# A change to a kernel

A Trainium2 kernel in raw Bass. Each change is traced through the code before it is run; then its result is given, and at the end why.

## The inputs

From the reference program:

~~~python
kernel_name = 'mk_conv_preact_d1_conv_nchw256_20b66c'
_drawn_inputs = setup_inputs
def setup_inputs(seed: int = 0):
    np.random.seed(seed)
    _w = jnp.asarray
    def _rec_inputs():
        import jax
        import jax.numpy as jnp
        _gk = jax.random.key(seed)
        x = -2.928e-05 + 0.1 * jax.random.normal(jax.random.fold_in(_gk, 1), (4, 256, 64, 64), jnp.float32)
        return x
    x = _rec_inputs()
    def _L0_conv_setup():
        import jax, jax.numpy as jnp
        import numpy as np
        B, C, H, W = (4, 256, 64, 64)
        CI = C // 2
        EPS = 1e-05
        key = jax.random.key(seed)
        ks = jax.random.split(key, 3)
        return {'x': jax.random.normal(ks[0], (B, C, H, W), dtype=jnp.float32) * 0.1, 'g_w': jax.random.normal(ks[1], (CI, C), dtype=jnp.float32) * 0.05, 'g_b': jnp.zeros((CI,), dtype=jnp.float32), 'W_w': jax.random.normal(ks[2], (C, CI), dtype=jnp.float32) * 0.05, 'W_b': jnp.zeros((C,), dtype=jnp.float32), 'gamma': jnp.ones((C,), dtype=jnp.float32), 'beta': jnp.zeros((C,), dtype=jnp.float32)}
    _L0_conv_all = _L0_conv_setup()
    _L0_conv_in = {k: v for k, v in _L0_conv_all.items() if k in ('g_w', 'g_b', 'W_w', 'W_b', 'gamma', 'beta', )}
    del _L0_conv_all
    return {
        "x": x,
        "L0_conv_g_w": _L0_conv_in["g_w"],
        "L0_conv_g_b": _L0_conv_in["g_b"],
        "L0_conv_W_w": _L0_conv_in["W_w"],
        "L0_conv_W_b": _L0_conv_in["W_b"],
        "L0_conv_gamma": _L0_conv_in["gamma"],
        "L0_conv_beta": _L0_conv_in["beta"],
    }
def setup_inputs(seed=0):
    import zlib
    import numpy as np
    out = dict(_drawn_inputs(seed))
    spreads = {'L0_conv_g_b': (0.0, 0.1),
     'L0_conv_W_b': (0.0, 0.1),
     'L0_conv_gamma': (1.0, 0.2),
     'L0_conv_beta': (0.0, 0.1)}
    factors = {}
    for name, (base, spread) in spreads.items():
        noise = np.random.default_rng([zlib.crc32(name.encode()), seed]).standard_normal(out[name].shape)
        drawn = base * np.exp(spread * noise) if base else spread * noise
        out[name] = jnp.asarray(drawn.astype(out[name].dtype))
    for name, factor in factors.items():
        out[name] = (out[name] * factor).astype(out[name].dtype)
    return out
~~~

## The kernel

This version passes the check below. Parts that the changes do not touch are left out, as marked.

~~~python
from contextlib import ExitStack
import concourse.bass as bass
from concourse import mybir
F32 = mybir.dt.float32
F32R = mybir.dt.float32r
ALU = mybir.AluOpType
ACT = mybir.ActivationFunctionType
AX = mybir.AxisListType
P = 128
B, C, N = 4, 256, 4096
CI = 128
K = C // P
W = 512
NB = N // W
T = W // P
TPB = NB * T
TILES = NB * TPB
GROUP = 8
GN_EPS, BN_EPS = 1e-5, 1e-5
SLOTS = 9
X_SLOT = 4
LBUFS = 1
HIS, LOS = 3, 2
LAG = 2
HEAD = 12
def pair(i, j):
    return i * NB - i * (i + 1) // 2 + (j - i - 1)
PAIRS = NB * (NB - 1) // 2
CHUNKS = [(j, c) for j in range(NB) for c in range(j, NB)]
CHUNK_NO = {jc: u for u, jc in enumerate(CHUNKS)}
SLOT = [0, 4, 1, 5, 6, 7, 2, 3,
# ... lines 32 to 38 left out
BEFORE = {u: max((v for v in range(u) if SLOT[v] == SLOT[u]), default=None) for u in range(len(CHUNKS))}
PRODUCTS_FROM = {j: (j - 1) * TPB for j in range(1, NB)} | {6: 5 * TPB - 8, 7: 5 * TPB + 8}
PRODUCTS = [(j, c, t) for j, c in CHUNKS for t in range(T)]
PRODUCT_NO = {jct: s for s, jct in enumerate(PRODUCTS)}
NPROD = len(PRODUCTS)
def turned_self(j, c):
    return c == j and 0 < j < NB - 1
def plan_tiles(j):
    first = j + 1 if turned_self(j, j) else j
    nr, nl = T * (NB - first), T * j
    if j == NB - 1:
        at = [0.04 * q for q in range(nr)]
    elif j == NB - 2:
        at = [0, 0.9, 0.95, 1]
    else:
# ... lines 54 to 59 left out
ORDER = [plan_tiles(j) for j in range(NB)]
def tile(p):
    j, i = divmod(p, TPB)
    c, r = ORDER[j][i]
    return j, c, r, c < j or turned_self(j, c)
LEFT = [p for p in range(TILES) if tile(p)[3]]
NLEFT = len(LEFT)
RIGHT = [p for p in range(TILES) if not tile(p)[3]]
LEFT_NO = {p: w for w, p in enumerate(LEFT)}
RIGHT_NO = {p: n for n, p in enumerate(RIGHT)}
LAST_LEFT = {max(p for p in LEFT if p // TPB == j): j for j in range(1, NB)}
LEFT_OF = {j: [w for w, p in enumerate(LEFT) if p // TPB == j] for j in range(1, NB)}
FULL = range(1, NB)
SPLIT = [p for p in range(TILES) if not (tile(p)[3] and p // TPB in FULL)]
SPLIT_NO = {p: n for n, p in enumerate(SPLIT)}
NSPLIT = len(SPLIT)
assert NSPLIT % LOS == 0
HI_BUF = [n % HIS for n in range(NSPLIT)]
HI_BEFORE = [max(q for q in range(n - 2 * HIS, n) if HI_BUF[q % NSPLIT] == HI_BUF[n]) for n in range(NSPLIT)]
def split_tile(n):
    return SPLIT[n % NSPLIT] + n // NSPLIT * TILES
def add_step(w):
    return max(LEFT[w] - 1, LEFT[w] // TPB * TPB)
ADDS_AT = [[w for w in range(NLEFT) if add_step(w) == p] for p in range(TILES)]
def left_done(v):
    return LEFT[max(v, LEFT_OF[LEFT[v] // TPB][2])] + 1
IN_PSUM = [p for p in range(TILES) if not tile(p)[3]]
PSUM_NO = {p: n for n, p in enumerate(IN_PSUM)}
def last_use(u):
    j, c = CHUNKS[u]
    return j * TPB + ORDER[j].index((c, T - 1))
def plan_products():
    at = {}
    for j in range(1, NB):
        n = T * (NB - j)
        steps = range(PRODUCTS_FROM[j], PRODUCTS_FROM[j] + (25 if j < 6 else 2 * n))
        where = [s for s in steps if not tile(s)[3]]
        more = [s for s in steps if tile(s)[3]]
        lack = n - len(where)
        if lack > 0:
            where = sorted(where + [more[q * len(more) // lack] if more else steps[-1] for q in range(lack)])
        made = [0, 0]
        for q in range(n):
            c, t = j + q // T, q % T
            u = CHUNK_NO[j, c]
            step = where[q * len(where) // n]
            if BEFORE[u] is not None:
                step = max(step, last_use(BEFORE[u]) + 1 + (t // 2 if j == 1 else t))
            if j == NB - 1:
                step = max(step, max(s for x, s in at.items() if x[0] == j - 1) + 3)
            at[j, c, t] = min(max(step, made[-1], made[-2] + 1), j * TPB - 1)
            made.append(at[j, c, t])
    return at
PRODUCT_STEP = plan_products()
PRODUCTS_AT = [[x for x in PRODUCTS if PRODUCT_STEP.get(x) == s] for s in range(TILES)]
TAKE_STEP = {x: max(s, min(s + 1, x[0] * TPB - 3)) for x, s in PRODUCT_STEP.items()}
TAKES_AT = [[x for x in PRODUCTS if TAKE_STEP.get(x) == s] for s in range(TILES)]
COLS_STEP = {j: max(TAKE_STEP[x] for x in PRODUCTS if x[0] == j) for j in range(1, NB)}
MERGE_STEP = {j: COLS_STEP[j] + (1 if j > 1 else 0) for j in range(1, NB)}
ROWS_STEP = {j: max(MERGE_STEP[j] + 1, LEFT[LEFT_OF[j - 1][-1]] - 5 if j > 5 else 0) for j in range(1, NB)}
COLS_OF = {s: j for j, s in COLS_STEP.items()}
MERGE_OF = {s: j for j, s in MERGE_STEP.items()}
ROWS_OF = {s: j for j, s in ROWS_STEP.items()}
FIRST_EXP = -5
def plan_exps():
    at = {}
    for j, c in CHUNKS:
        if turned_self(j, c):
            continue
        merged = MERGE_STEP[j] + 2 if j else 0
        for t in range(T):
            step = j * TPB + ORDER[j].index((c, 0)) - 7 + t
            at[j, c, t] = max(step, min(merged, j * TPB - LAG - 1)) if j else max(step, FIRST_EXP)
    return at
EXP_STEP = plan_exps()
assert all(s < j * TPB - LAG for j, s in MERGE_STEP.items())
EXPS_AT = {s: [x for x in PRODUCTS if EXP_STEP.get(x) == s] for s in range(FIRST_EXP, TILES)}
EXP_NO = {x: n for n, x in enumerate(x for s in range(FIRST_EXP, TILES) for x in EXPS_AT[s])}
NEXP = len(EXP_NO)
LAST_EXP = {j: max(EXP_NO[x] for x in EXP_NO if x[0] == j) for j in range(NB)}
SPILLS = {k: [u for u, (j, c) in enumerate(CHUNKS) if c > j and SLOT[u] == k] for k in range(SLOTS)}
LAST_IN_SLOT = {k: max(u for u in range(len(CHUNKS)) if SLOT[u] == k) for k in range(SLOTS)}
assert LEFT_NO[last_use(LAST_IN_SLOT[X_SLOT])] >= LEFT_OF[NB - 4][2]
X_STEP = [last_use(LAST_IN_SLOT[X_SLOT + c // 2]) + 1 + c % 2 for c in range(NB)]
STATS_STEP = [max(X_STEP[c] + 6, X_STEP[-1] + c - 4) for c in range(NB)]
GROUP_AT = STATS_STEP[-1] + 2
AVERAGE_AT = {GROUP_AT + 1: 0, GROUP_AT + 3: 1}
GROUP_STAGE = {GROUP_AT: 0, GROUP_AT + 2: 1, GROUP_AT + 4: 2, GROUP_AT + 5: 3}
XN_STEP = [GROUP_AT + 7 + 4 * c for c in range(NB)]
XN_OF = {s: c for c, s in enumerate(XN_STEP)}
STATS_OF = {s: c for c, s in enumerate(STATS_STEP)}
NEXT_AT, NEXT_TO = XN_STEP[0] + 5, TILES - 11
NEXT_PRODUCTS = {NEXT_AT + q * (NEXT_TO - NEXT_AT) // (T * NB - 1): x for q, x in enumerate(PRODUCTS[:T * NB])}
assert XN_STEP[0] > max(PRODUCT_STEP.values()) + 1 and len(NEXT_PRODUCTS) == T * NB and len(STATS_OF) == NB
assert max(NEXT_PRODUCTS) + 1 < TILES + FIRST_EXP
INVERT_AT, TAKE_AT, SCALE_AT, WY_AT = 0, 1, 2, (5, 9)
LATE = [1] * NB
G_AT = {T * (c - 1) - 2 + h: (c, h) for c in range(2, NB) for h in range(2)}
NEXT_G = range(2)
NEXT_G_AT = {TILES - 16 + 4 * c + h: (c, h) for c in NEXT_G for h in range(2)}
assert all(s > p for s, (c, h) in NEXT_G_AT.items() for p in range(TILES) if tile(p)[1] <= c)
SPARE_ROWS = [(h, c) for c in range(NB - 1) for h in range(2)]
SPARE_FROM = {c: max(p for p in SPLIT if tile(p)[1] == c) + 1 for c in range(NB - 1)}
SPARE_TO = {c: min([s for s, own in NEXT_G_AT.items() if own[0] == c], default=TILES + 2) for c in range(NB - 1)}
NBUFS = LBUFS + len(SPARE_ROWS)
LEAD = 12
# ... lines 166 to 169 left out
    buf, before, step = [], [], []
# ... lines 171 to 184 left out
LEFT_BUF, LEFT_BEFORE, LOAD_STEP = plan_buffers()
LOADS = {k: [w for w in range(NLEFT) if LEFT_BUF[w] == k] for k in range(NBUFS)}
assert all(EXP_STEP[tile(LEFT[w])[1], tile(LEFT[w])[0], 0] < LEFT[LEFT_BEFORE[w]] - LAG
           for w in range(NLEFT) if LEFT_BEFORE[w] is not None)
SPARE_LAST = {c: max(w for w in range(NLEFT) if LEFT_BUF[w] is not None and LEFT_BUF[w] >= LBUFS
                     and SPARE_ROWS[LEFT_BUF[w] - LBUFS][1] == c) for c in NEXT_G}
SLOT_USE = [last_use(LAST_IN_SLOT[k]) for k in range(SLOTS)]
SPILLS_AT = {}
# ... lines 193 to 195 left out
MAXROW_AT = {min(max(ROWS_STEP[j] + 2, LEFT[LEFT_OF[j - 1][-1]] - 1 if j > 1 else 0), LEFT[LEFT_OF[j][0]] - LAG - 1): j
             for j in range(1, NB)}
AHEAD = {s: min(w for w, p in enumerate(LEFT) if p > s + 6) for s in range(GROUP_AT + 2, max(NEXT_G_AT) + 1)}
FQ = 4
FW = N // FQ
FC = FW // W
PIECES = [(b, q) for b in range(B) for q in range(FQ)]
FIN_AT = {X_STEP[-1] + 2 + 3 * q: (True, 2, q) for q in range(FQ)}
LAST_PRODUCT = max(max(PRODUCT_STEP.values()), SLOT_USE[0], SLOT_USE[1])
FIN_ORDER = [(True, q // FQ, q % FQ) for q in range(2 * FQ)] + [(False, q // FQ, q % FQ) for q in range(2 * FQ)]
# ... lines 206 to 208 left out
def plan_shared(more):
    order = []
    for s in list(range(HEAD, TILES)) + list(range(HEAD)):
        jj, i = divmod(s, TPB)
        body = s >= HEAD
        if body and 0 < jj < NB - 1 and i == TPB - 1:
            order.append((0, "sum", jj, 0))
        if not body and i == INVERT_AT:
            order.append((0, "sum", NB - 1, 0))
        if i == INVERT_AT + 1:
            order.append((0, "inv", jj - 1 if body else NB - 1, 0))
        if s in G_AT and (body or more):
            order.append((int(not body), "g", *G_AT[s]))
        if more and s in NEXT_G_AT:
            order.append((1, "g", *NEXT_G_AT[s]))
        if i in WY_AT:
            order.append((0, "wy", jj - 1 if body else NB - 1, WY_AT.index(i)))
        if body and s in COLS_OF:
            order.append((0, "cols", COLS_OF[s], 0))
        if body and s in ROWS_OF:
            order.append((0, "rows", ROWS_OF[s], 0))
        if more and s in AVERAGE_AT:
            order.append((1, "gn", 0, AVERAGE_AT[s]))
    return order
SHARED = {more: plan_shared(more) for more in (False, True)}
LAST_HEAD_G = G_AT[max(s for s in G_AT if s < HEAD)]
def nonlocal_block(nc, x, wg, bg, ww, vec, out):
    spill = nc.dram_tensor("spill", [PAIRS, P, T, W], F32, kind="Internal").ap()
    yd = nc.dram_tensor("yd", [B, CI, N], F32, kind="Internal").ap()
    xd = x.rearrange("b (k p) n -> b p k n", p=P)
    outd = out.rearrange("b (k p) n -> b p k n", p=P)
    with ExitStack() as ctx:
        def sb(name, shape, dt=F32):
            return ctx.enter_context(nc.sbuf_tensor(name, shape, dt))
        def psum(name, shape):
            return ctx.enter_context(nc.psum_tensor(name, shape, F32))
        def sem(name):
            return ctx.enter_context(nc.semaphore(name))
        with ExitStack() as scope:
            def scoped(name, shape):
                return scope.enter_context(nc.sbuf_tensor(name, shape, F32R))
            xh = scoped("xh", [P, K, N])
            xl = scoped("xl", [P, K, N])
            gh = scoped("gh", [P, NB, T, CI])
            gl = scoped("gl", [P, NB, T, CI])
        fx_a = sb("fx_a", [P, K, N])
        fx_b = sb("fx_b", [P, K, N])
# ... lines 256 to 259 left out
        def xraw(c):
            return xs[:, K * c:K * (c + 1), :]
        def fx(b, k, q):
            if b == 2:
                return xs[:, K * FC * q + k:K * FC * (q + 1):K, :]
            return (fx_a, fx_b, None, fx_a)[b][:, k, q * FW:(q + 1) * FW].rearrange("p (a w) -> p a w", w=W)
        fy = [ring[:, 0:2, :, :].rearrange("p s t w -> p (s t w)"),
              ring[:, 2:4, :, :].rearrange("p s t w -> p (s t w)"),
              fy_c, fy_d]
        wraw = ring[:, 0, 0, 0:K * CI].rearrange("p (k c) -> p k c", k=K)
        colmax = sb("colmax", [P, NB - 1, W])
        gf = sb("gf", [P, NB, T, CI])
        lbuf = sb("lbuf", [P, LBUFS, W])
        phi = sb("phi", [P, HIS, W], F32R)
# ... lines 274 to 278 left out
        gavg = sb("gavg", [P, P])
        wgs = sb("wgs", [P, K, 2 * CI], F32R)
        wgh, wgl = wgs[:, :, 0:CI], wgs[:, :, CI:2 * CI]
        wwt = sb("wwt", [P, C])
        bgc = sb("bgc", [P, 2])
# ... lines 284 to 305 left out
        yps = bank[:, 4:6, :]
        lacc = bank[:, 6, :]
        sps = bank[:, 7, :]
        consts_in = sem("consts_in")
        consts_made = sem("consts_made")
# ... lines 311 to 324 left out
        g_made = sem("g_made")
        g_added = sem("g_added")
        gh_made = sem("gh_made")
        gl_made = sem("gl_made")
# ... lines 329 to 372 left out
        def spill_count(n, u):
            mine = SPILLS[SLOT[u]]
            return n * (16 * len(mine)) + 16 * (mine.index(u) + 1)
        def left_at(w):
            j, c, row, _ = tile(LEFT[w])
            if turned_self(j, c):
                return ring[:, SLOT[CHUNK_NO[j, c]], row, :]
            k = LEFT_BUF[w]
            if k < LBUFS:
                return lbuf[:, k, :]
            h, row = SPARE_ROWS[k - LBUFS]
            return (fy_c, fy_d)[h][:, row * W:(row + 1) * W]
        def whole(p):
            return pps[:, PSUM_NO[p] % 2, :] if p in PSUM_NO else left_at(LEFT_NO[p])
        @block.sync
        def _(sp):
            def load_x(n, c):
                cols = slice(c * W, (c + 1) * W)
                sp.dma_start(xraw(c), xd[bass.ds(n, 1), :, :, cols].rearrange("b p k n -> p (b k) n")
                             ).then_inc(x_in[c], 16)
            def send(n, u):
                sp.wait_ge(f_taken, n * NPROD + PRODUCT_NO[(*CHUNKS[u], T - 1)] + 1)
                sp.dma_start(spill[pair(*CHUNKS[u])], ring[:, SLOT[u], :, :]).then_inc(spilled[SLOT[u]], 16)
            def load_left(b, w):
                j, i, r, _ = tile(LEFT[w])
                v = LEFT_BEFORE[w]
                if v is not None:
                    sp.wait_ge(tile_used, b * TILES + left_done(v))
                elif LEFT_BUF[w] < LBUFS:
                    sp.wait_ge(spilled[SLOT[CHUNK_NO[i, j]]], spill_count(b, CHUNK_NO[i, j]))
                else:
                    sp.wait_ge(tile_used, b * TILES + LOAD_STEP[w])
                sp.dma_start(left_at(w), spill[pair(i, j), :, r, :]).then_inc(loaded[LEFT_BUF[w]], 16)
            def store_y(b, j):
                sp.wait_ge(y_made, b * NB + j + 1)
                sp.dma_start(yd[bass.ds(b, 1), :, j * W:(j + 1) * W].rearrange("b p w -> p (b w)"), yn[:, :]
                             ).then_inc(y_stored, 16)
            def load_final(is_x, b, q):
                cols = slice(q * FW, (q + 1) * FW)
                if is_x:
                    for k in range(K):
                        sp.dma_start(fx(b, k, q), xd[b, :, k, cols].rearrange("p (a w) -> p a w", w=W)
                                     ).then_inc(fin_x[b] if b < B - 1 else fin_x_last[q], 16)
                else:
                    sp.dma_start(fy[b][:, cols], yd[b, :, cols]).then_inc(fin_y[b], 16)
            def step(b, s, more, tail=False):
                for c in range(NB):
                    if more and X_STEP[c] == s:
                        sp.wait_ge(tile_used, b * TILES + s)
                        load_x(b + 1, c)
                for w in range(NLEFT):
                    if LOAD_STEP[w] == s:
                        load_left(b, w)
                for u in SPILLS_AT.get(s, []):
                    send(b, u)
                if more and s - 1 in NEXT_PRODUCTS:
                    j, c, t = NEXT_PRODUCTS[s - 1]
                    if c > j and t == T - 1:
                        send(b + 1, CHUNK_NO[j, c])
                j, i = divmod(s, TPB)
                if j >= 1 and i == SCALE_AT + LATE[j - 1] + 1:
                    store_y(b, j - 1)
                if tail and s == SCALE_AT + LATE[NB - 1] + 1:
                    store_y(b - 1, NB - 1)
                if not more and s in FIN_AT:
                    is_x, n, q = FIN_AT[s]
                    if q == 0:
                        use = {(True, 2): SLOT_USE[4:8], (False, 0): SLOT_USE[0:2], (False, 1): SLOT_USE[2:4]}
                        if (is_x, n) in use:
                            sp.wait_ge(tile_used, b * TILES + max(use[is_x, n]) + 1)
                            sp.wait_ge(left_added, b * NLEFT + LEFT_OF[NB - 4 if is_x else NB - 2][-1] + 1)
                        if is_x and n == 0:
                            sp.wait_ge(f_made, B * NPROD)
                        if not is_x and n == 0:
                            sp.wait_ge(y_stored, (B - 1) * (16 * NB))
                    load_final(is_x, n, q)
# ... lines 449 to 484 left out
        def _(pool):
            def rstd(n):
                pool.wait_ge(gn_var, n + 1)
                nc.gpsimd.tensor_tensor(gst[:, 3, :], gst[:, 2, :], neghalf[:, :], ALU.pow).then_inc(gn_rstd, 1)
            def make_xl(n, c):
                cols = slice(c * W, (c + 1) * W)
                pool.wait_ge(xh_made, n * NB + c + 1)
                nc.gpsimd.tensor_tensor(xl[:, :, cols], xraw(c), xh[:, :, cols].bitcast(F32),
                                        ALU.subtract).then_inc(xl_made, 1)
            def make_gl(b, c):
                pool.wait_ge(gh_made, b * NB + c + 1)
                nc.gpsimd.tensor_tensor(gl[:, c, :, :], gf[:, c, :, :], gh[:, c, :, :].bitcast(F32), ALU.subtract).then_inc(gl_made, 1)
            def image(b, more):
                for c in range(len(NEXT_G), NB):
                    make_gl(b, c)
                for w in range(NLEFT):
# ... lines 501 to 509 left out
                    if w == LEFT_OF[j][0]:
                        pool.wait_ge(maxrow_made, b * (NB - 1) + j)
                    if LEFT_BUF[w] is not None:
                        mine = LOADS[LEFT_BUF[w]]
                        pool.wait_ge(loaded[LEFT_BUF[w]], b * (16 * len(mine)) + 16 * (mine.index(w) + 1))
# ... lines 515 to 530 left out
            for c in range(NB):
                make_xl(0, c)
            for c in NEXT_G:
                make_gl(0, c)
            with pool.Fori(0, B - 1) as b:
# ... lines 536 to 540 left out
        def _(act):
            def make_xh(n, c, first=False):
                cols = slice(c * W, (c + 1) * W)
                act.wait_ge(gnp_made, n + 1)
                for k in range(K):
                    last = nc.scalar.activation(xraw(c)[:, k, :], xraw(c)[:, k, :], ACT.Identity,
                                                scale=gst[:, 3, k:k + 1], bias=gst[:, 4, k:k + 1])
                last.then_inc(xn_made, 1)
                act.wait_ge(xn_made, n * NB + c + 1)
                if c == 0 and not first:
                    act.wait_ge(f_made, n * NPROD)
                nc.scalar.copy(xh[:, :, cols], xraw(c)).then_inc(xh_made, 1)
            def make_gh(b, c, first=False):
                if not first:
                    if c in SPARE_LAST:
                        used = max([p for p in range(TILES) if tile(p)[1] == c] + [LEFT[SPARE_LAST[c]]])
                        act.wait_ge(tile_used, (b - 1) * TILES + used + 1)
                        act.wait_ge(left_added, (b - 1) * NLEFT + SPARE_LAST[c] + 1)
                    elif c == len(NEXT_G):
                        act.wait_ge(tile_used, b * TILES)
                        act.wait_ge(left_added, b * NLEFT)
                act.wait_ge(g_added, b * (2 * NB) + 2 * c + 2)
                nc.scalar.copy(gh[:, c, :, :], gf[:, c, :, :]).then_inc(gh_made, 1)
            def exp_right(b, j, c, t):
                u = CHUNK_NO[j, c]
                if t == 0:
                    act.wait_ge(max_made, b * NB + j + 1)
                    if c > j:
                        act.wait_ge(spilled[SLOT[u]], spill_count(b, u))
                nc.scalar.activation(ring[:, SLOT[u], t, :], ring[:, SLOT[u], t, :], ACT.Exp,
                                     bias=nmax[:, j % 3, t:t + 1], accum_out=rsum[:, j % 2, t, c:c + 1]
                                     ).then_inc(right_exp, 1)
            def take_maxrow(b, j):
                act.wait_ge(rows_made, b * (NB - 1) + j)
                if j > 1:
                    act.wait_ge(left_sub, b * NLEFT + LEFT_OF[j][0])
                nc.scalar.copy(maxrow[:, :], sps).then_inc(maxrow_made, 1)
            def exp_left(b, p):
                w = LEFT_NO[p]
                act.wait_ge(left_sub, b * NLEFT + w + 1)
                nc.scalar.activation(left_at(w), left_at(w), ACT.Exp).then_inc(left_exp, 1)
            def split_hi(b, p, first=False):
                if tile(p)[3]:
                    act.wait_ge(left_exp, b * NLEFT + LEFT_NO[p] + 1)
                else:
                    act.wait_ge(turned, b * (TILES - NLEFT) + RIGHT_NO[p] + 1)
                n = SPLIT_NO[p]
                if HI_BEFORE[n] >= 0 or not first:
                    act.wait_ge(tile_used, b * TILES + split_tile(HI_BEFORE[n]) + 1)
                nc.scalar.copy(phi[:, HI_BUF[n], :], whole(p)).then_inc(hi_made, 1)
            def take_left(b, j):
                act.wait_ge(left_added, b * NLEFT + LEFT_OF[j][-1] + 1)
                nc.scalar.copy(lsb[:, :], lacc).then_inc(left_taken, 1)
            def take_inverse(b, j):
                act.wait_ge(inverse_spread, b * NB + j + 1)
                if j > 0:
                    act.wait_ge(wy_made, b * (K * NB) + K * j)
                    act.wait_ge(y_stored, b * (16 * NB) + 16 * j)
                nc.scalar.copy(yn[:, :], sps).then_inc(inverse_taken, 1)
            def step(b, s, more, tail=False, first=False):
                j, i = divmod(s, TPB)
                if tail and s == TAKE_AT + 1:
                    take_inverse(b - 1, NB - 1)
                if tail and s == HEAD - 1:
                    act.wait_ge(wy_made, b * (K * NB))
                    act.wait_ge(y_stored, b * (16 * NB))
                if s in LAST_LEFT:
                    take_left(b, LAST_LEFT[s])
                if s in MAXROW_AT:
                    take_maxrow(b, MAXROW_AT[s])
                if s + LAG + 1 in LEFT_NO:
                    exp_left(b, s + LAG + 1)
                if s + LAG in SPLIT_NO:
                    split_hi(b, s + LAG, first)
                elif more and s + LAG >= TILES:
                    split_hi(b + 1, s + LAG - TILES)
                for x3 in EXPS_AT[s]:
                    exp_right(b, *x3)
                if more and s - TILES in EXPS_AT:
                    for x3 in EXPS_AT[s - TILES]:
                        exp_right(b + 1, *x3)
                if s - 1 in G_AT and G_AT[s - 1][1] == 1:
                    make_gh(b, G_AT[s - 1][0], first)
                if more and s - 1 in NEXT_G_AT and NEXT_G_AT[s - 1][1] == 1:
                    make_gh(b + 1, NEXT_G_AT[s - 1][0])
                if j >= 1 and i == TAKE_AT + LATE[j - 1]:
                    take_inverse(b, j - 1)
                if more and s in XN_OF:
                    make_xh(b + 1, XN_OF[s])
            act.wait_ge(consts_in, 16 * 4)
            nc.scalar.copy(wgh[:, :, :], wraw).then_inc(wg_hi, 1)
            for c in range(NB):
                make_xh(0, c, first=True)
            for c in NEXT_G:
                make_gh(0, c, first=True)
            for s in range(FIRST_EXP, 0):
                for x3 in EXPS_AT[s]:
                    exp_right(0, *x3)
                if s + LAG >= 0:
                    split_hi(0, s + LAG, first=True)
            for s in range(HEAD):
                step(0, s, True, first=True)
            with act.Fori(0, B - 1) as b:
                for s in range(HEAD, TILES):
                    step(b, s, True)
                for s in range(HEAD):
                    step(b + 1, s, True, tail=True)
            for s in range(HEAD, TILES):
                step(B - 1, s, False)
            take_inverse(B - 1, NB - 1)
            act.wait_ge(bn_ready, 1)
            for f, (b, q) in enumerate(PIECES):
                if b == B - 1:
                    act.wait_ge(fin_x_last[q], 16 * K)
                elif q == 0:
                    act.wait_ge(fin_x[b], 16 * K * FQ)
                for k in range(K):
                    px = fx(b, k, q)
                    last = nc.scalar.activation(px, px, ACT.Identity,
# ... lines 660 to 662 left out
        def _(dve):
            def count_x(n, c):
                dve.wait_ge(x_in[c], n * 16 + 16)
                for k in range(K):
                    last = nc.vector.bn_stats(bst[:, k, c, :], xraw(c)[:, k, :])
                last.then_inc(counted, 1)
            def group(n, stage):
                if stage == 0:
# ... lines 671 to 674 left out
                    last.then_inc(gn_in, 1)
                elif stage == 1:
                    dve.wait_ge(gn_avg, n * 2 + 1)
                    nc.vector.tensor_copy(gst[:, 0, :], sps[:, 0:K]).then_inc(gn_own, 1)
                    dve.wait_ge(gn_own, n * 3 + 1)
                    nc.vector.tensor_tensor(gst[:, 1, :], mv[:, :, 0], gst[:, 0, :], ALU.subtract).then_inc(gn_own, 1)
                    dve.wait_ge(gn_own, n * 3 + 2)
                    nc.vector.tensor_tensor(gst[:, 1, :], gst[:, 1, :], gst[:, 1, :], ALU.mult).then_inc(gn_own, 1)
                    dve.wait_ge(gn_own, n * 3 + 3)
                    nc.vector.tensor_tensor(gst[:, 1, :], gst[:, 1, :], mv[:, :, 1], ALU.add).then_inc(gn_in, 1)
                elif stage == 2:
                    dve.wait_ge(gn_avg, n * 2 + 2)
                    nc.vector.tensor_scalar(gst[:, 2, :], sps[:, K:2 * K], GN_EPS, None, ALU.add).then_inc(gn_var, 1)
                else:
                    dve.wait_ge(gn_rstd, n + 1)
                    nc.vector.tensor_tensor(gnp[:, bass.ds(n, 1), 0, :].rearrange("p b k -> p (b k)"), gst[:, 0, :],
                                            gst[:, 3, :], ALU.mult)
                    nc.vector.scalar_tensor_tensor(out=gst[:, 4, :], in0=gst[:, 0, :], scalar=-1.0, in1=gst[:, 3, :],
                                                   op0=ALU.mult, op1=ALU.mult)
                    nc.vector.tensor_scalar(gnp[:, bass.ds(n, 1), 1, :].rearrange("p b k -> p (b k)"), gst[:, 3, :],
                                            1.0, None, ALU.add).then_inc(gnp_made, 1)
            def add_g(n, c, h):
                dve.wait_ge(g_made, n * (2 * NB) + 2 * c + h + 1)
                nc.vector.tensor_reduce(gf[:, c, 2 * h:2 * h + 2, :], sps.rearrange("p (t o c) -> p t c o", t=T // 2, o=2),
                                        AX.X, ALU.add).then_inc(g_added, 1)
            def take_f(n, j, c, t, held=True):
                s = PRODUCT_NO[j, c, t]
                u = CHUNK_NO[j, c]
                if t == 0:
                    if BEFORE[u] is not None:
                        dve.wait_ge(tile_used, n * TILES + last_use(BEFORE[u]) + 1)
                    else:
                        if held:
                            dve.wait_ge(tile_used, n * TILES + SLOT_USE[SLOT[u]] + 1 - TILES)
                        if 0 <= SLOT[u] - X_SLOT < 4:
                            dve.wait_ge(xl_made, n * NB + 2 * (SLOT[u] - X_SLOT) + 2)
                dve.wait_ge(f_made, n * NPROD + s + 1)
                src = fps[:, s % 2, :]
                last = nc.vector.tensor_scalar(ring[:, SLOT[u], t, :], src, 1.0, None, ALU.mult, ALU.max,
                                               accum_out=rowm[:, t, c:c + 1])
                if c > j and (j > 0 or t > 0):
                    cm = colmax[:, c - 1, :]
                    if t > 0:
                        dve.wait_ge(f_taken, n * NPROD + s)
                    before = ring[:, SLOT[u], 0, :] if j == 0 and t == 1 else cm
                    last = nc.vector.tensor_tensor(cm, src, before, ALU.max)
                last.then_inc(f_taken, 1)
            def merge_max(n, j):
                own_max = rmax[:, j % 3, :]
                steps = n * (2 * NB - 1)
                dve.wait_ge(f_taken, n * NPROD + PRODUCT_NO[j, NB - 1, T - 1] + 1)
                if j == 0:
                    nc.vector.tensor_reduce(own_max, rowm[:, :, j:], AX.X, ALU.max).then_inc(max_own, 1)
                    dve.wait_ge(max_own, steps + 1)
                else:
                    nc.vector.tensor_reduce(mx[:, 0, :], rowm[:, :, j:], AX.X, ALU.max)
                    dve.wait_ge(cols_made, n * (NB - 1) + j)
                    nc.vector.tensor_reduce(mx[:, 1, :], sps.rearrange("p (t c) -> p t c", t=T),
                                            AX.X, ALU.max).then_inc(max_own, 1)
                    dve.wait_ge(max_own, steps + 2 * j)
                    nc.vector.tensor_tensor(own_max, mx[:, 0, :], mx[:, 1, :], ALU.max).then_inc(max_own, 1)
                    dve.wait_ge(max_own, steps + 2 * j + 1)
                nc.vector.tensor_scalar(nmax[:, j % 3, :], own_max, -1.0, None, ALU.mult).then_inc(max_made, 1)
            def split_lo(b, p, first=False):
                n = SPLIT_NO[p]
                dve.wait_ge(hi_made, b * NSPLIT + n + 1)
                if n >= LOS or not first:
                    dve.wait_ge(tile_used, b * TILES + split_tile(n - LOS) + 1)
                nc.vector.tensor_tensor(plo[:, n % LOS, :], whole(p), phi[:, HI_BUF[n], :].bitcast(F32),
                                        ALU.subtract).then_inc(lo_made, 1)
            def add_left(b, w):
                dve.wait_ge(left_exp, b * NLEFT + w + 1)
                of = LEFT_OF[LEFT[w] // TPB]
                if w == of[0]:
                    return
                if w == of[1]:
                    if of[0] > 0:
                        dve.wait_ge(left_taken, b * (NB - 1) + LEFT[w] // TPB - 1)
                    nc.vector.tensor_tensor(lacc, left_at(w), left_at(of[0]), ALU.add).then_inc(left_added, 2)
                else:
                    dve.wait_ge(left_added, b * NLEFT + w)
                    nc.vector.tensor_tensor(lacc, left_at(w), lacc, ALU.add).then_inc(left_added, 1)
            def sum_right(b, j):
                dve.wait_ge(right_exp, b * NEXP + LAST_EXP[j] + 1)
                first = j + 1 if turned_self(j, j) else j
                nc.vector.tensor_reduce(lsum[:, :], rsum[:, j % 2, :, first:], AX.X, ALU.add).then_inc(right_summed, 1)
            def invert(b, j):
                dve.wait_ge(right_summed, b * NB + j + 1)
                if j > 0:
                    dve.wait_ge(left_summed, b * (NB - 1) + j)
                    nc.vector.tensor_reduce(lside[:, :], sps.rearrange("p (t m) -> p t m", t=T), AX.X, ALU.add
                                            ).then_inc(side_summed, 1)
                    dve.wait_ge(side_summed, b * (NB - 1) + j)
                    nc.vector.tensor_tensor(lsum[:, :], lside[:, :], lsum[:, :], ALU.add).then_inc(summed, 1)
                    dve.wait_ge(summed, b * (NB - 1) + j)
                nc.vector.reciprocal(linv[:, :], lsum[:, :]).then_inc(inverted, 1)
            def scale(b, j):
                dve.wait_ge(inverse_taken, b * NB + j + 1)
                nc.vector.tensor_tensor(yn[:, :], yps[:, j % 2, :], yn[:, :], ALU.mult).then_inc(y_made, 1)
            def count_wy(b, j, h):
                dve.wait_ge(wy_made, b * (K * NB) + K * j + h + 1)
                nc.vector.bn_stats(bns[:, h, bass.ds(b * NB + j, 1), :].rearrange("p n s -> p (n s)"), sps
                                   ).then_inc(wy_counted, 1)
            def step(b, p, more, tail=False, first=False):
                j, i = divmod(p, TPB)
                if p in SPLIT_NO:
                    split_lo(b, p, first)
                for w in ADDS_AT[p]:
                    add_left(b, w)
                if p - 1 in G_AT:
                    add_g(b, *G_AT[p - 1])
                if more and p - 1 in NEXT_G_AT:
                    add_g(b + 1, *NEXT_G_AT[p - 1])
                if j >= 1 and i == INVERT_AT + LATE[j - 1]:
                    invert(b, j - 1)
                if more and p in GROUP_STAGE:
                    group(b + 1, GROUP_STAGE[p])
                for x3 in TAKES_AT[p]:
                    take_f(b, *x3, held=not first)
                if p in MERGE_OF:
                    merge_max(b, MERGE_OF[p])
                if j >= 1 and i == SCALE_AT + LATE[j - 1]:
                    scale(b, j - 1)
                if j >= 1 and i - 1 in WY_AT:
                    count_wy(b, j - 1, WY_AT.index(i - 1))
                if tail and i == INVERT_AT + 1:
                    invert(b - 1, NB - 1)
                if tail and i == SCALE_AT + 1:
                    scale(b - 1, NB - 1)
                if tail and i - 1 in WY_AT:
                    count_wy(b - 1, NB - 1, WY_AT.index(i - 1))
                if more and p in STATS_OF:
                    count_x(b + 1, STATS_OF[p])
                if more and p - 1 in NEXT_PRODUCTS:
                    take_f(b + 1, *NEXT_PRODUCTS[p - 1])
                    if p - 1 == max(NEXT_PRODUCTS):
                        merge_max(b + 1, 0)
                if i == TPB - 2:
                    sum_right(b, j)
            for i in range(NB):
                count_x(0, i)
            for stage in range(4):
                group(0, stage)
            dve.wait_ge(wg_hi, 1)
            nc.vector.tensor_tensor(wgl[:, :, :], wraw, wgh[:, :, :].bitcast(F32), ALU.subtract).then_inc(wg_lo, 1)
            dve.wait_ge(wg_lo, 1)
            for x3 in PRODUCTS[:T * NB]:
                take_f(0, *x3, held=False)
            merge_max(0, 0)
            for c in NEXT_G:
                for h in range(2):
                    add_g(0, c, h)
            for p in range(HEAD):
                step(0, p, True, first=True)
            with dve.Fori(0, B - 1) as b:
                for p in range(HEAD, TILES):
                    step(b, p, True)
                for p in range(HEAD):
                    step(b + 1, p, True, tail=True)
            for p in range(HEAD, TILES):
                step(B - 1, p, False)
            invert(B - 1, NB - 1)
            scale(B - 1, NB - 1)
            for h in range(K):
                count_wy(B - 1, NB - 1, h)
            dve.wait_ge(bias_made, 1)
            nc.vector.tensor_tensor(wbias[:, :], sps[:, 0:2 * K].rearrange("p (k o) -> p k o", o=2)[:, :, 0],
                                    vecs[:, 0, :], ALU.add).then_inc(bias_taken, 1)
            dve.wait_ge(wy_counted, B * K * NB)
            for k in range(K):
                last = nc.vector.bn_aggr(bnmv[:, k, :], bns[:, k, :, :])
            last.then_inc(bn_own, 1)
# ... lines 847 to 872 left out
        def _(pe):
            last_image = B - 1
            def average(n, stage, first=False):
                if not first:
                    shared_free(n, "gn", 0, stage)
                pe.wait_ge(gn_in, n * 2 + stage + 1)
                nc.tensor.matmul(sps[:, K * stage:K * (stage + 1)], gavg[:, :], gst[:, 1, :] if stage else mv[:, :, 0],
                                 start=True, stop=True).then_inc(gn_avg, 1)
            def multiply(n, j, c, t, first=False):
                s = PRODUCT_NO[j, c, t]
                if j == 0 and t == 0:
                    pe.wait_ge(xl_made, n * NB + c + 1)
                if s >= 2 or not first:
                    pe.wait_ge(f_taken, n * NPROD + s - 1)
                rows = slice(j * W + t * P, j * W + (t + 1) * P)
                own = t * P if c == j else 0
                cols = slice(c * W + own, (c + 1) * W)
                dst = fps[:, s % 2, own:]
                for k in range(K):
                    nc.tensor.matmul(dst, xh[:, k, rows], xh[:, k, cols], start=(k == 0), stop=False)
                    nc.tensor.matmul(dst, xh[:, k, rows], xl[:, k, cols], start=False, stop=False)
                    last = nc.tensor.matmul(dst, xl[:, k, rows], xh[:, k, cols], start=False, stop=(k == K - 1))
                if own:
                    pe.wait_ge(f_taken, n * NPROD + s)
                    for above in range(t):
                        last = nc.tensor.transpose(fps[:, s % 2, above * P:(above + 1) * P],
                                                   ring[:, SLOT[CHUNK_NO[j, c]], above, own:own + P], ident[:, :])
                last.then_inc(f_made, 1)
            def make_g(b, c, h, first=False):
                if not first:
                    shared_free(b, "g", c, h)
                elif c + h > 0:
                    pe.wait_ge(g_added, 2 * c + h)
                for r in range(2 * h, 2 * h + 2):
                    rows = slice(c * W + r * P, c * W + (r + 1) * P)
                    both = sps[:, r % 2 * 2 * CI:(r % 2 + 1) * 2 * CI]
                    high = sps[:, r % 2 * 2 * CI:r % 2 * 2 * CI + CI]
                    nc.tensor.matmul(both, xh[:, 0, rows], wgs[:, 0, :], start=True, stop=False)
                    for k in range(K):
                        nc.tensor.matmul(high, xl[:, k, rows], wgs[:, k, 0:CI], start=False, stop=False)
                    last = nc.tensor.matmul(both, xh[:, 1, rows], wgs[:, 1, :], start=False, stop=True)
                last.then_inc(g_made, 1)
            def turn(b, p, first=False):
                j, c, r, left = tile(p)
                if left:
                    return
                pe.wait_ge(right_exp, b * NEXP + max(EXP_NO[j, c, t] for t in range(T)) + 1)
                n = PSUM_NO[p]
                if n >= 2:
                    pe.wait_ge(lo_made, b * NSPLIT + SPLIT_NO[IN_PSUM[n - 2]] + 1)
                elif not first:
                    pe.wait_ge(lo_made, b * NSPLIT + SPLIT_NO[IN_PSUM[n - 2]] + 1 - NSPLIT)
                k = SLOT[CHUNK_NO[j, c]]
                for t in range(T):
                    last = nc.tensor.transpose(pps[:, n % 2, t * P:(t + 1) * P],
                                               ring[:, k, t, r * P:(r + 1) * P], ident[:, :])
                last.then_inc(turned, 1)
            def attend(b, p, first=False):
# ... lines 931 to 937 left out
                else:
# ... lines 939 to 941 left out
                    else:
                        pe.wait_ge(left_added, b * NLEFT + w + 1)
                if i == 0 and j != 1 and not first:
                    pe.wait_ge(y_made, b * NB + j - 1)
                begin, end = i == 0, i == TPB - 1
                if p not in SPLIT_NO:
                    nc.tensor.matmul(y, gf[:, c, r, :], left_at(LEFT_NO[p]), start=begin, stop=end).then_inc(tile_used, 1)
                    return
                n = SPLIT_NO[p]
# ... lines 951 to 954 left out
            def shared_free(n, kind, j, h=0):
                order = SHARED[not isinstance(n, int)]
                at = next(q for q, use in enumerate(order) if use[1:] == (kind, j, h))
                image = n - order[at][0]
                ahead, kind, j, h = order[at - 1] if at else (0, "g", *LAST_HEAD_G)
                n = image + ahead
                if kind == "g":
                    pe.wait_ge(g_added, n * (2 * NB) + 2 * j + h + 1)
                elif kind == "sum":
                    pe.wait_ge(summed, n * (NB - 1) + j)
                elif kind == "inv":
                    pe.wait_ge(inverse_taken, n * NB + j + 1)
                elif kind == "cols":
                    pe.wait_ge(max_made, n * NB + j + 1)
                elif kind == "rows":
                    pe.wait_ge(maxrow_made, n * (NB - 1) + j)
                elif kind == "gn" and h == 0:
                    pe.wait_ge(gn_own, n * 3 + 1)
                elif kind == "gn":
                    pe.wait_ge(gn_var, n + 1)
                elif kind == "wy":
                    pe.wait_ge(wy_counted, n * (K * NB) + K * j + h + 1)
            def turn_cols(b, j):
                shared_free(b, "cols", j)
                pe.wait_ge(f_taken, b * NPROD + PRODUCT_NO[j - 1, j, T - 1] + 1)
                for t in range(T):
                    last = nc.tensor.transpose(sps[:, t * P:(t + 1) * P], colmax[:, j - 1, t * P:(t + 1) * P],
                                               ident[:, :])
                last.then_inc(cols_made, 1)
            def spread_rows(b, j):
                shared_free(b, "rows", j)
                pe.wait_ge(max_made, b * NB + j + 1)
                for t in range(T):
                    last = nc.tensor.transpose(sps[:, t * P:(t + 1) * P], rmax[:, j % 3, t:t + 1].broadcast_to([P, P]),
                                               ident[:, :])
                last.then_inc(rows_made, 1)
            def sum_left(b, j):
                pe.wait_ge(left_taken, b * (NB - 1) + j)
                shared_free(b, "sum", j)
                for t in range(T):
                    last = nc.tensor.transpose(sps[:, t * P:(t + 1) * P], lsb[:, t * P:(t + 1) * P], ident[:, :])
                last.then_inc(left_summed, 1)
            def spread_inverse(b, j):
                pe.wait_ge(inverted, b * NB + j + 1)
                shared_free(b, "inv", j)
                for t in range(T):
                    last = nc.tensor.transpose(sps[:, t * P:(t + 1) * P], linv[:, t:t + 1].broadcast_to([P, P]),
                                               ident[:, :])
                last.then_inc(inverse_spread, 1)
            def project(b, j, h):
                pe.wait_ge(y_made, b * NB + j + 1)
                shared_free(b, "wy", j, h)
                nc.tensor.matmul(sps, wwt[:, h * P:(h + 1) * P], yn[:, :], start=True, stop=True
                                 ).then_inc(wy_made, 1)
            def step(b, p, more, tail=False, first=False):
                j, i = divmod(p, TPB)
                if p + LAG < TILES:
                    turn(b, p + LAG, first)
                elif more:
                    turn(b + 1, p + LAG - TILES)
                for x3 in PRODUCTS_AT[p]:
                    multiply(b, *x3)
                if more and p in NEXT_PRODUCTS:
                    multiply(b + 1, *NEXT_PRODUCTS[p])
                attend(b, p, first)
                if 0 < j < NB - 1 and i == TPB - 1:
                    sum_left(b, j)
                if tail and i == INVERT_AT:
                    sum_left(b - 1, NB - 1)
                if tail and i == INVERT_AT + 1:
                    spread_inverse(b - 1, NB - 1)
                if j >= 1 and i == INVERT_AT + LATE[j - 1]:
                    spread_inverse(b, j - 1)
                if p in G_AT:
                    make_g(b, *G_AT[p], first)
                if more and p in NEXT_G_AT:
                    make_g(b + 1, *NEXT_G_AT[p])
                if j >= 1 and i in WY_AT:
                    project(b, j - 1, WY_AT.index(i))
                if tail and i in WY_AT:
                    project(b - 1, NB - 1, WY_AT.index(i))
                if p in COLS_OF:
                    turn_cols(b, COLS_OF[p])
                if p in ROWS_OF:
                    spread_rows(b, ROWS_OF[p])
                if more and p in AVERAGE_AT:
                    average(b + 1, AVERAGE_AT[p])
            pe.wait_ge(consts_made, 1)
            for stage in range(2):
                average(0, stage, first=True)
            for x3 in PRODUCTS[:T * NB]:
                multiply(0, *x3, first=True)
            pe.wait_ge(wg_lo, 1)
            for c in NEXT_G:
                for h in range(2):
                    make_g(0, c, h, first=True)
            for p in range(LAG):
                turn(0, p, first=True)
            for p in range(HEAD):
                step(0, p, True, first=True)
            with pe.Fori(0, B - 1) as b:
                for p in range(HEAD, TILES):
                    step(b, p, True)
                for p in range(HEAD):
                    step(b + 1, p, True, tail=True)
            for p in range(HEAD, TILES):
                step(last_image, p, False)
            sum_left(last_image, NB - 1)
            spread_inverse(last_image, NB - 1)
            for h in range(K):
                project(last_image, NB - 1, h)
            pe.wait_ge(wy_counted, B * K * NB)
            for k in range(K):
                last = nc.tensor.matmul(sps[:, 2 * k:2 * k + 2], wwt[:, k * P:(k + 1) * P], bgc[:, :],
                                        start=True, stop=True)
            last.then_inc(bias_made, 1)
# ... lines 1071 to 1084 left out
_INS = ("x", "wg", "bg", "ww", "vec")
def kernel(x, L0_conv_g_w, L0_conv_g_b, L0_conv_W_w, L0_conv_W_b, L0_conv_gamma, L0_conv_beta):
# ... lines 1087 to 1099 left out
    args = [nc.dram_tensor(f"{n}_dram", given[n].shape, F32, kind="ExternalInput").ap() for n in _INS]
    out = nc.dram_tensor("out_dram", (B, C, N), F32, kind="ExternalOutput").ap()
# ... lines 1102 to 1105 left out
~~~

## The check

Each version is built for the chip and then run in the instruction-level simulator with its race detector on. The run must end, and the outputs must be finite and agree with the reference within bounds. A version can fail by a data race, a semaphore race, a deadlock, NaN or inf, wrong values, a read of memory that it has not written, or a refusal by the build. The simulator fills memory that was never written with NaN and refuses most reads of bytes that still belong to an earlier tile. The race detector takes semaphore waits and drains, with what follows from them, as order. Queue order serves between TensorE's matmuls and transposes, except in the row-tile case below; on another engine it does not order a compute instruction's write after an earlier compute instruction's read, whatever the distance. It also counts as data races, when nothing orders them, two engines on one PSUM bank and 32-partition quadrant, reads included; two matmuls from different row tiles of one tiling mode into one bank and quadrant; and two Pool instructions in which different Q7 cores both read or both write the same 16 partitions, the cores being counted from each operand's start partition. A wait on an engine's compute instruction covers its earlier compute instructions. Most reads of SBUF or PSUM bytes last written under another tensor's name are refused, padding included.

## Change 1, to the kernel above

~~~diff
--- before.py
+++ after.py
@@ -232,6 +232,7 @@
     return order
 SHARED = {more: plan_shared(more) for more in (False, True)}
 LAST_HEAD_G = G_AT[max(s for s in G_AT if s < HEAD)]
+FIRST_G = range(LAST_HEAD_G[0])
 def nonlocal_block(nc, x, wg, bg, ww, vec, out):
     spill = nc.dram_tensor("spill", [PAIRS, P, T, W], F32, kind="Internal").ap()
     yd = nc.dram_tensor("yd", [B, CI, N], F32, kind="Internal").ap()
@@ -631,11 +632,12 @@
             nc.scalar.copy(wgh[:, :, :], wraw).then_inc(wg_hi, 1)
             for c in range(NB):
                 make_xh(0, c, first=True)
-            for c in NEXT_G:
-                make_gh(0, c, first=True)
             for s in range(FIRST_EXP, 0):
                 for x3 in EXPS_AT[s]:
                     exp_right(0, *x3)
+                if s + LAG == 0:
+                    for c in NEXT_G:
+                        make_gh(0, c, first=True)
                 if s + LAG >= 0:
                     split_hi(0, s + LAG, first=True)
             for s in range(HEAD):
@@ -693,9 +695,10 @@
                                                    op0=ALU.mult, op1=ALU.mult)
                     nc.vector.tensor_scalar(gnp[:, bass.ds(n, 1), 1, :].rearrange("p b k -> p (b k)"), gst[:, 3, :],
                                             1.0, None, ALU.add).then_inc(gnp_made, 1)
-            def add_g(n, c, h):
+            def add_g(n, c, h, first=False):
                 dve.wait_ge(g_made, n * (2 * NB) + 2 * c + h + 1)
-                nc.vector.tensor_reduce(gf[:, c, 2 * h:2 * h + 2, :], sps.rearrange("p (t o c) -> p t c o", t=T // 2, o=2),
+                made = lacc if first and h == 1 and c in FIRST_G else sps
+                nc.vector.tensor_reduce(gf[:, c, 2 * h:2 * h + 2, :], made.rearrange("p (t o c) -> p t c o", t=T // 2, o=2),
                                         AX.X, ALU.add).then_inc(g_added, 1)
             def take_f(n, j, c, t, held=True):
                 s = PRODUCT_NO[j, c, t]
@@ -781,7 +784,7 @@
                     split_lo(b, p, first)
                 for w in ADDS_AT[p]:
                     add_left(b, w)
-                if p - 1 in G_AT:
+                if p - 1 in G_AT and not (first and G_AT[p - 1][0] in FIRST_G):
                     add_g(b, *G_AT[p - 1])
                 if more and p - 1 in NEXT_G_AT:
                     add_g(b + 1, *NEXT_G_AT[p - 1])
@@ -821,9 +824,9 @@
             for x3 in PRODUCTS[:T * NB]:
                 take_f(0, *x3, held=False)
             merge_max(0, 0)
-            for c in NEXT_G:
+            for c in FIRST_G:
                 for h in range(2):
-                    add_g(0, c, h)
+                    add_g(0, c, h, first=True)
             for p in range(HEAD):
                 step(0, p, True, first=True)
             with dve.Fori(0, B - 1) as b:
@@ -901,12 +904,13 @@
             def make_g(b, c, h, first=False):
                 if not first:
                     shared_free(b, "g", c, h)
-                elif c + h > 0:
-                    pe.wait_ge(g_added, 2 * c + h)
+                elif c > 0:
+                    pe.wait_ge(g_added, 2 * c + h - (1 if c in FIRST_G else 0))
+                made = lacc if first and h == 1 and c in FIRST_G else sps
                 for r in range(2 * h, 2 * h + 2):
                     rows = slice(c * W + r * P, c * W + (r + 1) * P)
-                    both = sps[:, r % 2 * 2 * CI:(r % 2 + 1) * 2 * CI]
-                    high = sps[:, r % 2 * 2 * CI:r % 2 * 2 * CI + CI]
+                    both = made[:, r % 2 * 2 * CI:(r % 2 + 1) * 2 * CI]
+                    high = made[:, r % 2 * 2 * CI:r % 2 * 2 * CI + CI]
                     nc.tensor.matmul(both, xh[:, 0, rows], wgs[:, 0, :], start=True, stop=False)
                     for k in range(K):
                         nc.tensor.matmul(high, xl[:, k, rows], wgs[:, k, 0:CI], start=False, stop=False)
@@ -1025,7 +1029,7 @@
                     spread_inverse(b - 1, NB - 1)
                 if j >= 1 and i == INVERT_AT + LATE[j - 1]:
                     spread_inverse(b, j - 1)
-                if p in G_AT:
+                if p in G_AT and not (first and G_AT[p][0] in FIRST_G):
                     make_g(b, *G_AT[p], first)
                 if more and p in NEXT_G_AT:
                     make_g(b + 1, *NEXT_G_AT[p])
@@ -1045,7 +1049,7 @@
             for x3 in PRODUCTS[:T * NB]:
                 multiply(0, *x3, first=True)
             pe.wait_ge(wg_lo, 1)
-            for c in NEXT_G:
+            for c in FIRST_G:
                 for h in range(2):
                     make_g(0, c, h, first=True)
             for p in range(LAG):
~~~

### Trace

1. The diff, hunk by hunk.
   - Module: new name `FIRST_G = range(LAST_HEAD_G[0])`.
   - ACT prologue: `make_gh` for `NEXT_G` moves from before the exps to s = -2 (`gh`, `gh_made`, `g_added`).
   - DVE `add_g`: with `first`, h = 1 and c in `FIRST_G`, it reads `lacc` (bank 6) in place of `sps` (bank 7).
   - DVE `step`: skips `add_g` for those c when `first`.
   - DVE prologue: `add_g` runs over `FIRST_G`.
   - PE `make_g`: new wait count, and destination `made`.
   - PE `step` and prologue: the mirror of the DVE hunks.

2. Values. NB = 8, T = 4, TPB = 32, HEAD = 12. `G_AT` holds 2,3:(2,0),(2,1); 6,7:(3,·); 10,11:(4,·); 14,15:(5,·); up to 22,23:(7,·). The largest key below 12 is 11, so `LAST_HEAD_G` = (4,1) and `FIRST_G` = 0..3. `NEXT_G` = 0..1. The name is defined after `LAST_HEAD_G` and before the function that uses it.

3. Is each g half made once and added once in image 0? PE prologue: c = 0..3, both halves, 8 `g_made`. PE head steps: p = 2, 3, 6, 7 skipped; p = 10, 11 make (4,0), (4,1), giving 10. DVE prologue: 8 adds. DVE head: p = 3, 4, 7, 8 skipped; p = 11 adds (4,0). p = 12 lies in the loop body with b = 0 and adds (4,1), `first` False, from `sps`. PE made (4,1) with c = 4 outside `FIRST_G`, so also in `sps`. Writer and reader agree on the bank for every half, the one straddling the loop boundary included.

4. Do PE's waits free the right bank? `g_added` number 2c+h+1 ends the read of (c,h).
   - (0,0): no wait, `sps`. (0,1): no wait, `lacc`.
   - (1,0): 2+0-1 = 1, the read of (0,0) in `sps`. (1,1): waits 2, the read of (0,1) in `lacc`.
   - (3,0): waits 5, which is (2,0). (3,1): waits 6, which is (2,1).
   - (4,0): 8-0 = 8, everything before. (4,1): waits 9.
   Every overwrite waits for the last reader of its own bank, and the two engines can be at work together only on banks 6 and 7 separately, so there is no collision.

5. First touches. `sps` was used by `average` for the group statistics before (0,0). PE passes `pe.wait_ge(wg_lo, 1)`, which DVE raises after all four `group` stages, so those reads are complete. `lacc` has no earlier printed user: `add_left` starts with j = 1 and `take_left` is later still. Its view has the same shape as `sps`, 512 fp32 in one bank, and belongs to the same `bank` tensor, so the reduce pattern and matmul outputs stay legal.

6. Accumulation in bank 6. For r = 2: `both` = columns 0:256 with start=True, two `high` matmuls on 0:128, then `both` with start=False. For r = 3: columns 256:512, whose start=True clears the bits of the whole bank, but r = 2 has already finished. The Trainium skill's PSUM page says such a clear touches bits and not data, and that matmuls complete in program order. Both sums hold.

7. Can the later DVE write to `lacc` race with the early DVE read in `add_g(0,3,1)`? Queue order on DVE does not cover a write after a read. The first writer is `add_left` at `w == of[1]` for j = 1; as `of[0]` is 0, no `left_taken` wait stands there, only `left_exp` ≥ 2. Where does ACT raise that? In `exp_left` at s = p - 3 for left tiles with p ≥ 32, so s ≥ 29. ACT's `make_gh(0, 3)` runs at s = 8, since `G_AT[7]` = (3,1), and waits for `g_added` ≥ 2*3+2 = 8. Hence read, then `g_added` 8, then the ACT wait, then `left_exp`, then the DVE wait. PE's bank 6 writes precede that read through `g_made` 8. The chain is complete.

8. ACT reorder: what did the exps at s = -5..-2 get from the removed waits for `g_added` 2 and 4? They now rely on `max_made` ≥ 1 and, for c > 0, `spilled`. `max_made` comes from `merge_max(0,0)`, after all takes of row 0, their `f_made` waits and the colmax reads of `ring`. The product transposes that read `ring` come before `f_made`. The raw x in slots 4..7 is covered through `xh_made`, then `xl_made`, then the take in DVE. `wraw` in slot 0 was read by DVE before its takes and by ACT before `wg_hi`. Nothing in the exps touches `gh` or `gf`.

9. Does the move lose or repeat a copy? `s + LAG == 0` holds once, at s = -2, inside range(-5, 0). `gh_made` counts c = 0, 1 there, then c = 2 at s = 4 and c = 3 at s = 8, so Pool's `gh_made` c+1 keeps its meaning. `gf[:, c]` for c = 2, 3 is now written earlier, with no previous reader in image 0.

10. Cycles? DVE: 32 takes, `merge_max`, then adds waiting for `g_made`. PE: 32 products, `wg_lo`, then eight `make_g` waiting for `g_added`, then `turn(0,0)` on `right_exp`. ACT exps need `max_made` and spills; the spills that `send` issues need only `f_taken`. ACT's `make_gh(0,1)` needs `g_added` 4, reached without ACT. Pool then gets `gh_made` 1 and 2. DVE's added adds wait for no ACT exp, turn or attend. No cycle closes. SP's initial lines and part of `attend` are left out; no increment they could wait for was removed.

11. Inputs of the earlier c = 2, 3 halves: `xh` and `xl` for every c up to 7 are waited for by `multiply` at j = 0, t = 0 (`xl_made` up to 8), before any `make_g`. `wgs` is covered by `wg_lo`.

12. Later images: `first` is False in the loop and tail steps, so `sps` and `shared_free` are as before. The first body use of `sps` waits for `g_added` ≥ 10, matching (4,1). In the printed head only g halves use `sps`.

13. Weighing. The riskiest new access is the use of `lacc` for g beside the first `add_left` write; ACT's `act.wait_ge(g_added, b * (2 * NB) + 2 * c + 2)` at c = 3, ahead of `left_exp`, closes it. Counts, banks and order agree, so the forecast is a pass.

Verdict before the run: it passes the check (chance of passing: 94 in 100).

### Result

The version passed the check. It also gave the right result on a Trainium2 chip.

## Why change 1 passed

A near version failed with a data race:

~~~text
RaceCondition: Single-core race (core 0)
READ(gf) without proper synchronization with prior op WRITE(gf) which is DVE instruction #125, but this READ is only synchronized with DVE instructions through #124.
Prior Instruction I-5055 : DVE TensorReduce wait:S[g_made]>=R[DVE_tmp_5052] out=[dt.float32@gf_set+2304:[[4096, 128], [1, 256]]] in=[dt.float32@bank_set+3584:[[4096, 128], [256, 2], [1, 128], [128, 2]]] op=AluOpType.add axis=AxisListType.X  update:S[g_added]++1
Current Instruction I-2103 : ACT TensorCopy wait:S[g_added]>=R[Activation_tmp_2100] out=[dt.float32r@gh_set+2048:[[4096, 128], [1, 512]]] in=[dt.float32@gf_set+2048:[[4096, 128], [1, 512]]]  update:S[gh_made]++1
~~~

From that version to this one:

~~~diff
--- before.py
+++ after.py
@@ -233,5 +233,5 @@
 SHARED = {more: plan_shared(more) for more in (False, True)}
 LAST_HEAD_G = G_AT[max(s for s in G_AT if s < HEAD)]
-FIRST_G = range(LAST_HEAD_G[0] + 1)
+FIRST_G = range(LAST_HEAD_G[0])
 def nonlocal_block(nc, x, wg, bg, ww, vec, out):
     spill = nc.dram_tensor("spill", [PAIRS, P, T, W], F32, kind="Internal").ap()
@@ -698,5 +698,5 @@
             def add_g(n, c, h, first=False):
                 dve.wait_ge(g_made, n * (2 * NB) + 2 * c + h + 1)
-                made = lacc if first and h == 1 else sps
+                made = lacc if first and h == 1 and c in FIRST_G else sps
                 nc.vector.tensor_reduce(gf[:, c, 2 * h:2 * h + 2, :], made.rearrange("p (t o c) -> p t c o", t=T // 2, o=2),
                                         AX.X, ALU.add).then_inc(g_added, 1)
@@ -785,5 +785,5 @@
                 for w in ADDS_AT[p]:
                     add_left(b, w)
-                if p - 1 in G_AT and not first:
+                if p - 1 in G_AT and not (first and G_AT[p - 1][0] in FIRST_G):
                     add_g(b, *G_AT[p - 1])
                 if more and p - 1 in NEXT_G_AT:
@@ -906,6 +906,6 @@
                     shared_free(b, "g", c, h)
                 elif c > 0:
-                    pe.wait_ge(g_added, 2 * c + h - 1)
-                made = lacc if first and h == 1 else sps
+                    pe.wait_ge(g_added, 2 * c + h - (1 if c in FIRST_G else 0))
+                made = lacc if first and h == 1 and c in FIRST_G else sps
                 for r in range(2 * h, 2 * h + 2):
                     rows = slice(c * W + r * P, c * W + (r + 1) * P)
@@ -1030,6 +1030,6 @@
                 if j >= 1 and i == INVERT_AT + LATE[j - 1]:
                     spread_inverse(b, j - 1)
-                if p in G_AT and not first:
-                    make_g(b, *G_AT[p])
+                if p in G_AT and not (first and G_AT[p][0] in FIRST_G):
+                    make_g(b, *G_AT[p], first)
                 if more and p in NEXT_G_AT:
                     make_g(b + 1, *NEXT_G_AT[p])
~~~

The risk is at the seam between the peeled head and the loop. The code gives `HEAD` = 12, `G_AT[11]` = (4,1), and DVE adds a half one step after PE makes it, at p = 12. That step is in the loop body, where `first` is False, so no guard on `first` can suppress it. `FIRST_G = range(LAST_HEAD_G[0])` stops at c = 3. The (4,0) half is therefore added at p = 11 and (4,1) once at p = 12, both from `sps`, as PE makes them at p = 10 and 11.

The near version had `range(LAST_HEAD_G[0] + 1)`. Its prologue already added (4,0) and (4,1), bringing `g_added` to 10, and p = 12 added (4,1) again. The message shows that repeat: I-5055 writes gf at 2304 = 4*512 + 256 from bank offset 3584 = 7*512, which is `sps`. I-2103 is `make_gh` for c = 4, reading gf from 2048. Its `g_added` wait of 2*4+2 = 10 was already met by the prologue, so the eleventh add is unordered with it.

In this version the tenth increment is the p = 12 add itself. Bank 6 is safe because ACT waits for `g_added` 8 in `make_gh(0, 3)` before any `left_exp`, and the first `lacc` write waits for `left_exp`.

The trace in hindsight. Step 3 decided it: it followed (4,1) across the loop boundary, at p = 12 with `first` False, and counted ten halves, each made and added once. The near version breaks exactly that count. Step 4 closes the two-bank waits (1 and 2 for c = 1, 8 and 9 for c = 4) and step 7 the later `lacc` write, with `exp_left` at s ≥ 29 and `make_gh(0, 3)` at s = 8. Step 10 left SP's initial lines and part of `attend` open; the passing run settles that no deadlock arises there. The chip run also gave the right result.

To carry over. When work is hoisted from a peeled head into a prologue, find the step of each engine that handles the last hoisted item; if a consumer lags by one step and lands in the loop body, a guard on `first` leaves it to run twice and its semaphore counts one too many.
